# Split of the group-norm statistics between the Vector and Scalar engines, with a reordered prologue, start-up loads and mask transfers

A Trainium2 kernel in raw Bass, reviewed for correctness before it was run.

## The reference

~~~python
import numpy as np
import jax
import jax.numpy as jnp
def _softmax(x, axis=-1):
    return jax.nn.softmax(x, axis=axis)
def _gelu(x):
    return jax.nn.gelu(x, approximate=True)
def _silu(x):
    return jax.nn.silu(x)
def _sigmoid(x):
    return jax.nn.sigmoid(x)
def _layernorm(x, axis=-1, eps=1e-5):
    m = jnp.mean(x, axis=axis, keepdims=True)
    v = jnp.var(x, axis=axis, keepdims=True)
    return (x - m) / jnp.sqrt(v + eps)
def _scatter_add(tgt, idx, src, axis=0):
    return tgt.at[idx].add(src)
def _segment_sum(src, seg, n):
    return jax.ops.segment_sum(src, seg, n)
kernel_name = 'mk_conv_preact_d1_conv_nchw128_7919fc'
def setup_inputs(seed: int = 0):
    np.random.seed(seed)
    _w = jnp.asarray
    def _rec_inputs():
        import jax
        import jax.numpy as jnp
        _gk = jax.random.key(seed)
        x = -0.0002091 + 1 * jax.random.normal(jax.random.fold_in(_gk, 1), (16, 128, 112, 112), jnp.float32)
        return x
    x = _rec_inputs()
    def _L0_conv_setup():
        import jax, jax.numpy as jnp
        import numpy as np
        BLOCK = 4
        KEEP = 2
        def nm_sparsify_last(t, m=BLOCK, n=KEEP):
            shape = t.shape
            b = t.reshape(-1, m)
            a = jnp.abs(b)
            topv, _ = jax.lax.top_k(a, n)
            thr = topv[:, n - 1:n]
            keep = (a >= thr) & (a != 0.0)
            return jnp.where(keep, b, 0.0).reshape(shape)
        def sparsify_input(x):
            xc = jnp.transpose(x, (0, 2, 3, 1))
            xc = nm_sparsify_last(xc)
            return jnp.transpose(xc, (0, 3, 1, 2))
        def sparsify_weight(w):
            wc = jnp.transpose(w, (0, 2, 3, 1))
            wc = nm_sparsify_last(wc)
            return jnp.transpose(wc, (0, 3, 1, 2))
        key = jax.random.key(seed)
        k1, k2, k3 = jax.random.split(key, 3)
        x = jax.random.normal(k1, (16, 128, 112, 112), dtype=jnp.float32)
        weight = jax.random.normal(k2, (128, 128, 3, 3), dtype=jnp.float32) * 0.05
        bias_p = jax.random.normal(k3, (128,), dtype=jnp.float32)
        return {'x': x, 'weight': weight, 'bias_p': bias_p}
    _L0_conv_all = _L0_conv_setup()
    _L0_conv_in = {k: v for k, v in _L0_conv_all.items() if k in ('weight', 'bias_p', )}
    del _L0_conv_all
    return {
        "x": x,
        "L0_conv_weight": _L0_conv_in["weight"],
        "L0_conv_bias_p": _L0_conv_in["bias_p"],
    }
def reference(x, L0_conv_weight, L0_conv_bias_p):
    import jax
    import jax.numpy as jnp
    def _L0_conv_ref(x, weight, bias_p):
        import jax, jax.numpy as jnp
        import numpy as np
        BLOCK = 4
        KEEP = 2
        def nm_sparsify_last(t, m=BLOCK, n=KEEP):
            shape = t.shape
            b = t.reshape(-1, m)
            a = jnp.abs(b)
            topv, _ = jax.lax.top_k(a, n)
            thr = topv[:, n - 1:n]
            keep = (a >= thr) & (a != 0.0)
            return jnp.where(keep, b, 0.0).reshape(shape)
        def sparsify_input(x):
            xc = jnp.transpose(x, (0, 2, 3, 1))
            xc = nm_sparsify_last(xc)
            return jnp.transpose(xc, (0, 3, 1, 2))
        def sparsify_weight(w):
            wc = jnp.transpose(w, (0, 2, 3, 1))
            wc = nm_sparsify_last(wc)
            return jnp.transpose(wc, (0, 3, 1, 2))
        xs = sparsify_input(x)
        ws = sparsify_weight(weight)
        out = jax.lax.conv_general_dilated(xs, ws, window_strides=(1, 1), padding=((1, 1), (1, 1)), lhs_dilation=(1, 1), rhs_dilation=(1, 1), dimension_numbers=('NCHW', 'OIHW', 'NCHW'), feature_group_count=1)
        return out + bias_p[None, :, None, None]
    def _gn(v, G=32, eps=1e-5):
        B_, C_, H_, W_ = v.shape
        g = v.reshape(B_, G, C_ // G, H_, W_)
        m = jnp.mean(g, axis=(2, 3, 4), keepdims=True)
        s = jnp.var(g, axis=(2, 3, 4), keepdims=True)
        return ((g - m) / jnp.sqrt(s + eps)).reshape(v.shape)
    def _ln_c(v, eps=1e-6):
        m = jnp.mean(v, axis=1, keepdims=True)
        s = jnp.var(v, axis=1, keepdims=True)
        return (v - m) / jnp.sqrt(s + eps)
    def _ln_t(v, eps=1e-5):
        m = jnp.mean(v, axis=-1, keepdims=True)
        s = jnp.var(v, axis=-1, keepdims=True)
        return (v - m) / jnp.sqrt(s + eps)
    def _to_tokens(v):
        B_, C_, H_, W_ = v.shape
        return v.reshape(B_, C_, H_ * W_).transpose(0, 2, 1)
    def _from_tokens(t, like):
        B_, C_, H_, W_ = like.shape
        return t.transpose(0, 2, 1).reshape(B_, C_, H_, W_)
    x = x + _L0_conv_ref(_gn(x), L0_conv_weight, L0_conv_bias_p)
    return x
_drawn_inputs = setup_inputs
def setup_inputs(seed=0):
    import zlib
    import numpy as np
    out = dict(_drawn_inputs(seed))
    spreads = {}
    factors = {}
    for name, (base, spread) in spreads.items():
        noise = np.random.default_rng([zlib.crc32(name.encode()), seed]).standard_normal(out[name].shape)
        drawn = base * np.exp(spread * noise) if base else spread * noise
        out[name] = jnp.asarray(drawn.astype(out[name].dtype))
    for name, factor in factors.items():
        out[name] = (out[name] * factor).astype(out[name].dtype)
    return out
~~~

## The kernel before

This version passed the check below.

~~~python
from contextlib import ExitStack
import numpy as np
import concourse.bass as bass
from concourse import mybir
ALU = mybir.AluOpType
ACT = mybir.ActivationFunctionType
F32 = mybir.dt.float32
F16 = mybir.dt.float16
U32 = mybir.dt.uint32
U8 = mybir.dt.uint8
P = 128
IMAGES, H, W = 16, 112, 112
PIX = H * W
BLOCK = 4
GROUPS = P // BLOCK
TAPS = 9
EPS = 1e-5
CHUNKS = 7
CROWS = H // CHUNKS
CPIX = CROWS * W
QUARTERS = P // GROUPS
QPIX = CPIX // QUARTERS
PAIRS = CROWS // 2
QUADS = 2
QROWS = CROWS // QUADS
QP = QROWS // 2
TPIX = QP * W
BN = 448
BNS = CPIX // BN
XSCALE = 128.0
WSCALE = 4096.0
TINY = 2.0 ** -100
MSCALE = 2.0 ** -13
def conv_kernel(nc, x, weight, bias, ident, inject, avg_chan, avg_block, out):
    x_chan = x.rearrange("b c h w -> b c (h w)")
    out_chan = out.rearrange("b c h w -> b c (h w)")
    x_block = x.rearrange("b (g j) h w -> b g j (h w)", j=BLOCK)
    w_rows = weight.rearrange("o c kh kw -> o (c kh kw)")
    bias_col = bias.rearrange("(p a) -> p a", a=1)
    with ExitStack() as ctx:
        def sb(name, shape, dt):
            return ctx.enter_context(nc.sbuf_tensor(name, shape, dt))
        def sem(name):
            return ctx.enter_context(nc.semaphore(name))
        xs = sb("xs", [P, 2, PIX], F32)
        x16 = sb("x16", [P, 2, H + 2, W], F16)
        v16 = sb("v16", [P, 2, 4, 2, PAIRS, W], F16)
        m16 = sb("m16", [P, 2, 2, TPIX], F16)
        xb = sb("xb", [P, BLOCK, QPIX], F32)
        tmp = sb("tmp", [P, BLOCK, QPIX], F32)
        mask_b = sb("mask_b", [P, BLOCK, QPIX], U8)
        mask_c = sb("mask_c", [P, CPIX], U8)
        z = sb("z", [P, CPIX], F32)
        stage = sb("stage", [P, CROWS, W], F32)
        w_hi = sb("w_hi", [P, TAPS, P], F16)
        w_lo = sb("w_lo", [P, TAPS, P], F16)
        w_sum = sb("w_sum", [P, 2, 2, 3, P], F16)
        ident_s = sb("ident_s", [P, P], F16)
        inject_s = sb("inject_s", [P, 2, P], F16)
        avg_c = sb("avg_c", [P, P], F32)
        avg_b = sb("avg_b", [P, P], F32)
        bias_s = sb("bias_s", [P, 1], F32)
        w_pow = sb("w_pow", [P, 4], F32)
        bstat = sb("bstat", [P, CHUNKS * BNS, 6], F32)
        cstat = sb("cstat", [P, 2], F32)
        small = sb("small", [P, 6], F32)
        params = sb("params", [P, 2, 3], F32)
        banks = ctx.enter_context(nc.psum_tensor("banks", [P, 2, 4, 512], F32))
        w_trans = banks[:, :, :, :].rearrange("p a b n -> p (a b) n").bitcast(F16)
        mean_c_ps = banks[:, 0, 3, TPIX:TPIX + 1]
        mean_b_ps = banks[:, 0, 3, TPIX + 1:TPIX + 2]
        var_ps = banks[:, 1, 3, TPIX:TPIX + 1]
        at = [0]
        def weight_space(n, dt=F32):
            words = n if dt == F32 else n // 2
            at[0] += words
            view = xs[:, 1, at[0] - words:at[0]]
            return view if dt == F32 else view.bitcast(dt)
        WN = P * TAPS
        wraw, wabs, wmask, wsp, wlo32 = (weight_space(WN) for _ in range(5))
        wmin, wmax = weight_space(WN // 2), weight_space(WN // 2)
        whr, wlr = weight_space(WN, F16), weight_space(WN, F16)
        outer = weight_space(WN // 3)
        wsum = [[weight_space(WN // 3, F16) for _ in range(2)] for _ in range(2)]
        turned = [(whr.rearrange("o (c t) -> o c t", t=TAPS)[:, :, n], w_hi[:, n, :]) for n in range(TAPS)]
        turned += [(wlr.rearrange("o (c t) -> o c t", t=TAPS)[:, :, n], w_lo[:, n, :]) for n in (0, 1, 2, 6, 7, 8)]
        turned += [(wsum[n][m].rearrange("o (c k) -> o c k", k=3)[:, :, k], w_sum[:, n, m, k, :])
                   for n in range(2) for m in range(2) for k in range(3)]
        WEIGHTS = len(turned)
        consts_in = sem("consts_in")
        x_loaded = [[sem(f"x_loaded{p}{k}") for k in range(CHUNKS)] for p in range(2)]
        stored = [[sem(f"stored{p}{k}") for k in range(CHUNKS)] for p in range(2)]
        xb_loaded = sem("xb_loaded")
        zeroed = sem("zeroed")
        w_step = sem("w_step")
        w_abs_done = sem("w_abs_done")
        w_ready = sem("w_ready")
        w_turned = sem("w_turned")
        w_kept = sem("w_kept")
        bn_done = sem("bn_done")
        chan_stats = sem("chan_stats")
        group_mean = sem("group_mean")
        mean_kept = sem("mean_kept")
        negmean_kept = sem("negmean_kept")
        mean_off = sem("mean_off")
        chan_var = sem("chan_var")
        group_var = sem("group_var")
        var_eps = sem("var_eps")
        root = sem("root")
        inv_root = sem("inv_root")
        root_twice = sem("root_twice")
        inv_twice = sem("inv_twice")
        scale_kept = sem("scale_kept")
        abs_done = sem("abs_done")
        pair_min = sem("pair_min")
        pair_max = sem("pair_max")
        max_of_min = sem("max_of_min")
        min_of_max = sem("min_of_max")
        thr_done = sem("thr_done")
        mask_done = sem("mask_done")
        mask_out_done = sem("mask_out_done")
        mask_moved = sem("mask_moved")
        z_done = sem("z_done")
        hi_done = sem("hi_done")
        lo_done = sem("lo_done")
        v_done = sem("v_done")
        m_done = sem("m_done")
        m_kept = sem("m_kept")
        quad_done = sem("quad_done")
        set_free = sem("set_free")
        stage_free = sem("stage_free")
        mask_dram = nc.dram_tensor("mask_dram", (QUARTERS, P * QPIX), U8).ap()
        mask_out = mask_dram.rearrange("q (g n) -> (q g) n", g=GROUPS)
        mask_in = mask_dram.rearrange("q (p n) -> p q n", n=QPIX)
        block = ctx.enter_context(nc.Block())
        def slots(eng, slot):
            def image(i, p):
                b = 2 * i + p
                for s in range(CHUNKS):
                    slot(i, b, p, s, CHUNKS * b + s)
            with eng.Fori(0, IMAGES // 2 - 1) as i:
                image(i, 0)
                image(i, 1)
            image(IMAGES // 2 - 1, 0)
            image(IMAGES // 2 - 1, 1)
        def exists(c):
            return not isinstance(c, int) or c < IMAGES * CHUNKS
        def ahead(i, p, s, n):
            m = CHUNKS * p + s + n
            return i + m // (2 * CHUNKS), m // CHUNKS % 2, m % CHUNKS
        def pix(k):
            return slice(k * CPIX, (k + 1) * CPIX)
        def rows(part, k):
            return x16[:, part, 1 + k * CROWS:1 + (k + 1) * CROWS, :].rearrange("p h w -> p (h w)")
        @block.sync
        def _(sp):
            def load_block(b, k):
                for q in range(QUARTERS):
                    px = slice(k * CPIX + q * QPIX, k * CPIX + (q + 1) * QPIX)
                    sp.dma_start(xb[GROUPS * q:GROUPS * (q + 1), :, :],
                                 x_block[b, :, :, px]).then_inc(xb_loaded, 16)
            def move_mask(c, following):
                sp.wait_ge(mask_done, c + 1)
                sp.dma_start(mask_out, mask_b[:, :, :].rearrange("p j n -> p (j n)")).then_inc(mask_out_done, 16)
                if following is not None:
                    load_block(*following)
                sp.wait_ge(mask_out_done, 16 * (c + 1))
                sp.dma_start(mask_c[:, :].rearrange("p (q n) -> p q n", q=QUARTERS), mask_in).then_inc(mask_moved, 16)
            sp.dma_start(wraw, w_rows).then_inc(consts_in, 16)
            sp.dma_start(bias_s[:, :], bias_col).then_inc(consts_in, 16)
            sp.dma_start(ident_s[:, :], ident).then_inc(consts_in, 16)
            sp.dma_start(inject_s[:, :, :], inject).then_inc(consts_in, 16)
            sp.dma_start(avg_c[:, :], avg_chan).then_inc(consts_in, 16)
            sp.dma_start(avg_b[:, :], avg_block).then_inc(consts_in, 16)
            load_block(0, 0)
            for c in range(4):
                move_mask(c, (0, c + 1))
            def slot(i, b, p, s, t):
                if exists(t + 4):
                    fi, fp, fk = ahead(i, p, s, 5)
                    move_mask(t + 4, (2 * fi + fp, fk) if exists(t + 5) else None)
            slots(sp, slot)
        @block.gpsimd
        def _(pool):
            for k in range(CHUNKS):
                pool.dma_start(xs[:, 0, pix(k)], x_chan[0, :, pix(k)]).then_inc(x_loaded[0][k], 16)
            nc.gpsimd.memset(x16[:, :, 0, :], 0.0).then_inc(zeroed, 1)
            nc.gpsimd.memset(x16[:, :, H + 1, :], 0.0).then_inc(zeroed, 1)
            pool.wait_ge(w_turned, WEIGHTS)
            for k in range(CHUNKS):
                pool.dma_start(xs[:, 1, pix(k)], x_chan[1, :, pix(k)]).then_inc(x_loaded[1][k], 16)
            def slot(i, b, p, s, t):
                pool.wait_ge(stage_free, t + 2)
                pool.dma_start(out_chan[b, :, pix(s)], xs[:, p, pix(s)]).then_inc(stored[p][s], 16)
                if exists(t + 2 * CHUNKS):
                    pool.wait_ge(stored[p][s], 16 * (i + 1))
                    pool.dma_start(xs[:, p, pix(s)], x_chan[b + 2, :, pix(s)]).then_inc(x_loaded[p][s], 16)
            slots(pool, slot)
            for p in range(2):
                for k in range(CHUNKS):
                    pool.wait_ge(stored[p][k], 16 * (IMAGES // 2))
        @block.scalar
        def _(act):
            def absolute(c, i, p, k):
                act.wait_ge(xb_loaded, 64 * (c + 1))
                if k == 0:
                    act.wait_ge(negmean_kept, 2 * i + p + 1)
                nc.scalar.activation(xb[:, :, :], xb[:, :, :], ACT.Abs, bias=params[:, p, 1:2],
                                     scale=1.0).then_inc(abs_done, 1)
            def high(c, i, p, k):
                act.wait_ge(z_done, c + 1)
                if k == 0:
                    act.wait_ge(scale_kept, 2 * i + p + 1)
                nc.scalar.activation(rows(0, k), z[:, :], ACT.Copy, scale=params[:, p, 2:3]).then_inc(hi_done, 1)
            def square_root(n):
                act.wait_ge(var_eps, n + 1)
                nc.scalar.activation(small[:, 3:4], small[:, 2:3], ACT.Sqrt).then_inc(root, 1)
            def keep_m(t, q):
                act.wait_ge(m_done, QUADS * t + q + 1)
                nc.scalar.activation(m16[:, q, :, :], banks[:, q, 2:4, 0:TPIX], ACT.Copy,
                                     scale=MSCALE).then_inc(m_kept, 1)
            def evacuate(t, q):
                act.wait_ge(quad_done, QUADS * t + q + 1)
                if q == 0:
                    act.wait_ge(stage_free, t + 1)
                dst = stage[:, q * QROWS:(q + 1) * QROWS, :].rearrange("p (r e) w -> p e r w", e=2)
                src = banks[:, q, 0:2, 0:TPIX].rearrange("p e (r w) -> p e r w", w=W)
                nc.scalar.activation(dst, src, ACT.Identity, bias=bias_s[:, 0:1],
                                     scale=w_pow[:, 3:4]).then_inc(set_free, 1)
            act.sem_inc(set_free, 2)
            act.wait_ge(consts_in, 96)
            nc.scalar.activation(wabs, wraw, ACT.Abs).then_inc(w_abs_done, 1)
            square_root(0)
            for c in range(3):
                absolute(c, 0, 0, c)
                high(c, 0, 0, c)
            absolute(3, 0, 0, 3)
            absolute(4, 0, 0, 4)
            def slot(i, b, p, s, t):
                if s == 3 and exists(t + CHUNKS):
                    square_root(b + 1)
                keep_m(t, 0)
                evacuate(t, 0)
                keep_m(t, 1)
                if exists(t + 3):
                    high(t + 3, *ahead(i, p, s, 3))
                evacuate(t, 1)
                if exists(t + 5):
                    absolute(t + 5, *ahead(i, p, s, 5))
            slots(act, slot)
        @block.vector
        def _(dve):
            V = nc.vector
            def stats(i, p, k):
                dve.wait_ge(x_loaded[p][k], 16 * (i + 1))
                for m in range(BNS):
                    px = k * CPIX + m * BN
                    ins = V.bn_stats(out=bstat[:, k * BNS + m, :], in_=xs[:, p, px:px + BN])
                ins.then_inc(bn_done, 1)
            def channel_stats():
                V.bn_aggr(out=cstat[:, :], in_=bstat[:, :, :].rearrange("p a b -> p (a b)")).then_inc(chan_stats, 1)
            def keep_means(n, p):
                dve.wait_ge(group_mean, n + 1)
                V.tensor_copy(params[:, p, 0:1], mean_c_ps).then_inc(mean_kept, 1)
                V.tensor_scalar(params[:, p, 1:2], mean_b_ps, -1.0, None, ALU.mult).then_inc(negmean_kept, 1)
                dve.wait_ge(mean_kept, n + 1)
                V.tensor_tensor(small[:, 0:1], cstat[:, 0:1], params[:, p, 0:1], ALU.subtract).then_inc(mean_off, 1)
                dve.wait_ge(mean_off, n + 1)
                V.scalar_tensor_tensor(out=small[:, 1:2], in0=small[:, 0:1], scalar=small[:, 0:1],
                                       in1=cstat[:, 1:2], op0=ALU.mult, op1=ALU.add).then_inc(chan_var, 1)
            def keep_var(n):
                dve.wait_ge(group_var, n + 1)
                V.tensor_scalar(small[:, 2:3], var_ps, EPS, None, ALU.add).then_inc(var_eps, 1)
            def keep_scale(n, p):
                dve.wait_ge(root, n + 1)
                V.reciprocal(small[:, 4:5], small[:, 3:4]).then_inc(inv_root, 1)
                dve.wait_ge(inv_root, n + 1)
                V.scalar_tensor_tensor(out=small[:, 5:6], in0=small[:, 2:3], scalar=small[:, 4:5],
                                       in1=small[:, 3:4], op0=ALU.mult, op1=ALU.add).then_inc(root_twice, 1)
                dve.wait_ge(root_twice, n + 1)
                V.reciprocal(small[:, 4:5], small[:, 5:6]).then_inc(inv_twice, 1)
                dve.wait_ge(inv_twice, n + 1)
                V.tensor_scalar(params[:, p, 2:3], small[:, 4:5], 2.0 * XSCALE, None, ALU.mult).then_inc(scale_kept, 1)
            def find_mask(c):
                dve.wait_ge(abs_done, c + 1)
                V.tensor_tensor(tmp[:, 0:2, :], xb[:, 0:2, :], xb[:, 2:4, :], ALU.min).then_inc(pair_min, 1)
                V.tensor_tensor(tmp[:, 2:4, :], xb[:, 0:2, :], xb[:, 2:4, :], ALU.max).then_inc(pair_max, 1)
                dve.wait_ge(pair_min, c + 1)
                V.tensor_tensor(tmp[:, 0, :], tmp[:, 0, :], tmp[:, 1, :], ALU.max).then_inc(max_of_min, 1)
                dve.wait_ge(pair_max, c + 1)
                V.tensor_tensor(tmp[:, 2, :], tmp[:, 2, :], tmp[:, 3, :], ALU.min).then_inc(min_of_max, 1)
                dve.wait_ge(max_of_min, c + 1)
                dve.wait_ge(min_of_max, c + 1)
                V.tensor_tensor(tmp[:, 1, :], tmp[:, 0, :], tmp[:, 2, :], ALU.max).then_inc(thr_done, 1)
                dve.wait_ge(thr_done, c + 1)
                V.tensor_tensor(mask_b[:, :, :], xb[:, :, :], tmp[:, 1:2, :].to_broadcast([P, BLOCK, QPIX]),
                                ALU.is_ge).then_inc(mask_done, 1)
            def sparse(c, i, p, k):
                dve.wait_ge(mask_moved, 16 * (c + 1))
                V.scalar_tensor_tensor(out=z[:, :], in0=xs[:, p, pix(k)], scalar=params[:, p, 0:1],
                                       in1=mask_c[:, :], op0=ALU.subtract, op1=ALU.mult).then_inc(z_done, 1)
            def low(c, i, p, k):
                dve.wait_ge(hi_done, c + 1)
                V.scalar_tensor_tensor(out=rows(1, k), in0=z[:, :], scalar=params[:, p, 2:3], in1=rows(0, k),
                                       op0=ALU.mult, op1=ALU.subtract).then_inc(lo_done, 1)
            def combine(c, i, p, k, lows):
                dve.wait_ge(lo_done, lows)
                ring = (p * CHUNKS + k) % 2
                d0, d1, d2, d3 = (x16[:, :, k * CROWS + n:k * CROWS + n + CROWS - 1:2, :] for n in range(4))
                V.tensor_tensor(v16[:, ring, 0], d0, d2, ALU.subtract)
                V.tensor_tensor(v16[:, ring, 1], d1, d2, ALU.add)
                V.tensor_tensor(v16[:, ring, 2], d2, d1, ALU.subtract)
                V.tensor_tensor(v16[:, ring, 3], d3, d1, ALU.subtract).then_inc(v_done, 1)
            def residual(t, k, p):
                dve.wait_ge(set_free, QUADS * (t + 1) + 2)
                V.tensor_tensor(xs[:, p, pix(k)], xs[:, p, pix(k)], stage[:, :, :].rearrange("p h w -> p (h w)"),
                                ALU.add).then_inc(stage_free, 1)
            dve.sem_inc(stage_free, 1)
            steps = [0]
            def step(ins, wait=True):
                steps[0] += 1
                ins.then_inc(w_step, 1)
                if wait:
                    dve.wait_ge(w_step, steps[0])
            def by_four(v):
                return v.rearrange("o (g j t) -> o g j t", j=BLOCK, t=TAPS)
            def by_two(v):
                return v.rearrange("o (g j t) -> o g j t", j=2, t=TAPS)
            def tap_row(v, n):
                return v.rearrange("o (c r k) -> o c r k", r=3, k=3)[:, :, n, :]
            dve.wait_ge(w_abs_done, 1)
            step(V.tensor_tensor(by_two(wmin), by_four(wabs)[:, :, 0:2, :], by_four(wabs)[:, :, 2:4, :], ALU.min))
            step(V.tensor_tensor(by_two(wmax), by_four(wabs)[:, :, 0:2, :], by_four(wabs)[:, :, 2:4, :], ALU.max))
            w_thr, w_min = by_two(wmin)[:, :, 0, :], by_two(wmax)[:, :, 0, :]
            step(V.tensor_tensor(w_thr, w_thr, by_two(wmin)[:, :, 1, :], ALU.max))
            step(V.tensor_tensor(w_min, w_min, by_two(wmax)[:, :, 1, :], ALU.min))
            step(V.tensor_tensor(w_thr, w_thr, w_min, ALU.max))
            for j in range(BLOCK):
                step(V.tensor_tensor(by_four(wmask)[:, :, j, :], by_four(wabs)[:, :, j, :], w_thr, ALU.is_ge),
                     wait=False)
            step(V.tensor_reduce(w_pow[:, 0:1], wabs, mybir.AxisListType.X, ALU.max))
            step(V.tensor_tensor(wsp, wraw, wmask, ALU.mult))
            step(V.tensor_scalar(w_pow[:, 0:1], w_pow[:, 0:1], TINY, None, ALU.max))
            step(V.tensor_scalar(w_pow[:, 1:2].bitcast(U32), w_pow[:, 0:1].bitcast(U32), 0x7F800000, None,
                                 ALU.bitwise_and))
            step(V.reciprocal(w_pow[:, 2:3], w_pow[:, 1:2]))
            step(V.tensor_scalar(w_pow[:, 3:4], w_pow[:, 1:2], 1.0 / (XSCALE * WSCALE), None, ALU.mult))
            step(V.tensor_scalar(wsp, wsp, w_pow[:, 2:3], WSCALE, ALU.mult, ALU.mult))
            step(V.tensor_copy(whr, wsp))
            step(V.tensor_tensor(wlo32, wsp, whr, ALU.subtract))
            step(V.tensor_copy(wlr, wlo32))
            outer3 = outer.rearrange("o (c k) -> o c k", k=3)
            for n, w in enumerate((wsp, wlo32)):
                step(V.tensor_tensor(outer3, tap_row(w, 0), tap_row(w, 2), ALU.add))
                for m, op in enumerate((ALU.add, ALU.subtract)):
                    step(V.tensor_tensor(wsum[n][m].rearrange("o (c k) -> o c k", k=3), outer3, tap_row(w, 1), op))
            dve.sem_inc(w_ready, 1)
            for n, (src, dst) in enumerate(turned):
                dve.wait_ge(w_turned, n + 1)
                V.tensor_copy(dst, w_trans[:, n % 8, 0:P]).then_inc(w_kept, 1)
            for k in range(CHUNKS):
                stats(0, 0, k)
            dve.wait_ge(bn_done, CHUNKS)
            channel_stats()
            keep_means(0, 0)
            keep_var(0)
            keep_scale(0, 0)
            dve.wait_ge(zeroed, 2)
            for c in range(3):
                find_mask(c)
                sparse(c, 0, 0, c)
                low(c, 0, 0, c)
                if c:
                    combine(c - 1, 0, 0, c - 1, c + 1)
            find_mask(3)
            for k in range(12 - CHUNKS):
                stats(0, 1, k)
            def slot(i, b, p, s, t):
                if s == 2 and exists(t + CHUNKS):
                    channel_stats()
                if s == 3 and exists(t + CHUNKS):
                    keep_var(b + 1)
                if exists(t + 3):
                    sparse(t + 3, *ahead(i, p, s, 3))
                if exists(t + 4):
                    find_mask(t + 4)
                if s == 2 and exists(t + CHUNKS):
                    keep_means(b + 1, 1 - p)
                if s == 3 and exists(t + CHUNKS):
                    keep_scale(b + 1, 1 - p)
                if exists(t + 12):
                    stats(*ahead(i, p, s, 12))
                if s == 1 and exists(t + CHUNKS):
                    dve.wait_ge(bn_done, CHUNKS * (b + 2))
                if exists(t + 3):
                    low(t + 3, *ahead(i, p, s, 3))
                if exists(t + 2):
                    dve.wait_ge(quad_done, QUADS * (t + 1))
                    combine(t + 2, *ahead(i, p, s, 2), t + 4 if exists(t + 3) else t + 3)
                residual(t, s, p)
            slots(dve, slot)
        @block.tensor
        def _(pe):
            def mean_products(n):
                pe.wait_ge(chan_stats, n + 1)
                nc.tensor.matmul(mean_c_ps, avg_c[:, :], cstat[:, 0:1], start=True, stop=True)
                nc.tensor.matmul(mean_b_ps, avg_b[:, :], cstat[:, 0:1], start=True, stop=True).then_inc(group_mean, 1)
            def var_product(n):
                pe.wait_ge(chan_var, n + 1)
                nc.tensor.matmul(var_ps, avg_c[:, :], small[:, 1:2], start=True, stop=True).then_inc(group_var, 1)
            def quad(t, p, s, q):
                r0 = s * CROWS + q * QROWS
                ring = (p * CHUNKS + s) % 2
                bank = [banks[:, q, n, 0:TPIX].rearrange("p (r w) -> p r w", w=W) for n in range(4)]
                def product(dst, w, src, dx, **flags):
                    u, v = max(0, -dx), min(W, W - dx)
                    return nc.tensor.matmul(dst[:, :, u:v], w, src[:, :, u + dx:v + dx], **flags)
                def correction(dst, kind, lo_w, hi_w, start, stop=False):
                    for dx in (0, -1, 1):
                        for part, w in ((0, lo_w), (1, hi_w)):
                            ins = product(dst, w(dx), v16[:, ring, kind, part, q * QP:(q + 1) * QP, :], dx,
                                          start=start and dx == 0 and part == 0,
                                          stop=stop and dx == 1 and part == 1)
                    return ins
                pe.wait_ge(set_free, QUADS * t + q + 1)
                for m in range(2):
                    ins = correction(bank[2 + m], 1 + m, lambda dx: w_sum[:, 1, m, dx + 1, :],
                                     lambda dx: w_sum[:, 0, m, dx + 1, :], True, True)
                ins.then_inc(m_done, 1)
                for odd in range(2):
                    for n, (dy, dx) in enumerate(sorted(((dy, dx) for dy in (-1, 0, 1) for dx in (-1, 0, 1)),
                                                        key=lambda d: d != (0, 0))):
                        r = 1 + r0 + odd + dy
                        product(bank[odd], w_hi[:, (dy + 1) * 3 + dx + 1, :], x16[:, 0, r:r + QROWS - 1:2, :], dx,
                                start=n == 0, stop=False)
                    edge = 6 * odd
                    correction(bank[odd], 3 * odd, lambda dx: w_lo[:, edge + dx + 1, :],
                               lambda dx: w_hi[:, edge + dx + 1, :], False)
                pe.wait_ge(m_kept, QUADS * t + q + 1)
                for odd in range(2):
                    for m in range(2):
                        ins = nc.tensor.matmul(banks[:, q, odd, 0:TPIX], inject_s[:, odd & m, :], m16[:, q, m, :],
                                               start=False, stop=m == 1)
                ins.then_inc(quad_done, 1)
            pe.wait_ge(w_ready, 1)
            for n, (src, dst) in enumerate(turned):
                if n >= 8:
                    pe.wait_ge(w_kept, n - 7)
                nc.tensor.transpose(w_trans[:, n % 8, 0:P], src, ident_s[:, :]).then_inc(w_turned, 1)
            pe.wait_ge(w_kept, WEIGHTS)
            mean_products(0)
            var_product(0)
            pe.wait_ge(var_eps, 1)
            def slot(i, b, p, s, t):
                pe.wait_ge(v_done, t + 1)
                more = exists(t + CHUNKS)
                if s == 3 and more:
                    pe.wait_ge(negmean_kept, b + 2)
                quad(t, p, s, 0)
                if s == 2 and more:
                    mean_products(b + 1)
                if s == 3 and more:
                    pe.wait_ge(var_eps, b + 2)
                quad(t, p, s, 1)
                if s == 2 and more:
                    var_product(b + 1)
            slots(pe, slot)
_OUT = (IMAGES, P, H, W)
def kernel(x, L0_conv_weight, L0_conv_bias_p):
    import concourse.bacc as bacc
    from concourse.bass_utils import run_bass_kernel_spmd
    nc = bacc.Bacc("TRN2", target_bir_lowering=False, num_devices=1, dynamic_dma_scratch_size=2048)
    chan, spot = np.arange(P), np.arange(P)
    eye = np.eye(P, dtype=np.float16)
    inject = eye * np.float16(0.5 / MSCALE)
    arrays = {
        "x": np.ascontiguousarray(x),
        "weight": np.ascontiguousarray(L0_conv_weight),
        "bias": np.ascontiguousarray(L0_conv_bias_p),
        "ident": eye,
        "inject": np.stack([inject, -inject], axis=1),
        "avg_chan": ((chan[:, None] // BLOCK == spot[None, :] // BLOCK) / BLOCK).astype(np.float32),
        "avg_block": ((chan[:, None] // BLOCK == spot[None, :] % GROUPS) / BLOCK).astype(np.float32),
    }
    args = [nc.dram_tensor(n, a.shape, mybir.dt.from_np(a.dtype), kind="ExternalInput").ap() for n, a in arrays.items()]
    out = nc.dram_tensor("out", _OUT, F32, kind="ExternalOutput").ap()
    conv_kernel(nc, *args, out)
    r = run_bass_kernel_spmd(nc, [arrays], core_ids=[0])
    return r.results[0]["out"]
~~~

## The change

The change takes load off the Vector engine by letting the Scalar engine compute the statistics of four of the seven chunks of each image. It does so as shifted sums and sums of squares through `accum_out`, and `finish_tuples` turns them into (count, mean, M2) tuples that `bn_aggr` merges with the `bn_stats` tuples. The prologue is rearranged so that weight preparation starts as soon as the weights land, on their own semaphore `w_in`, and overlaps the statistics of image 0. The mask return now goes ahead of the next block load. A single-buffered `m16`, a compact `w_lo` and a smaller DMA scratch make room for `junk`.

~~~diff
--- before.py
+++ after.py
@@ -26,8 +26,9 @@
 QP = QROWS // 2
 TPIX = QP * W
 BN = 448
 BNS = CPIX // BN
+DVE_STATS, ACT_STATS = (0, 4, 6), (1, 2, 3, 5)
 XSCALE = 128.0
 WSCALE = 4096.0
 TINY = 2.0 ** -100
 MSCALE = 2.0 ** -13
@@ -44,25 +45,31 @@
             return ctx.enter_context(nc.semaphore(name))
         xs = sb("xs", [P, 2, PIX], F32)
         x16 = sb("x16", [P, 2, H + 2, W], F16)
         v16 = sb("v16", [P, 2, 4, 2, PAIRS, W], F16)
-        m16 = sb("m16", [P, 2, 2, TPIX], F16)
+        m16 = sb("m16", [P, 2, TPIX], F16)
         xb = sb("xb", [P, BLOCK, QPIX], F32)
         tmp = sb("tmp", [P, BLOCK, QPIX], F32)
         mask_b = sb("mask_b", [P, BLOCK, QPIX], U8)
         mask_c = sb("mask_c", [P, CPIX], U8)
         z = sb("z", [P, CPIX], F32)
         stage = sb("stage", [P, CROWS, W], F32)
         w_hi = sb("w_hi", [P, TAPS, P], F16)
-        w_lo = sb("w_lo", [P, TAPS, P], F16)
+        w_lo = sb("w_lo", [P, 2, 3, P], F16)
         w_sum = sb("w_sum", [P, 2, 2, 3, P], F16)
         ident_s = sb("ident_s", [P, P], F16)
         inject_s = sb("inject_s", [P, 2, P], F16)
         avg_c = sb("avg_c", [P, P], F32)
         avg_b = sb("avg_b", [P, P], F32)
         bias_s = sb("bias_s", [P, 1], F32)
         w_pow = sb("w_pow", [P, 4], F32)
-        bstat = sb("bstat", [P, CHUNKS * BNS, 6], F32)
+        NBN = 2 * BNS * len(DVE_STATS)
+        NACT = len(ACT_STATS)
+        tuples = sb("tuples", [P, NBN + NACT, 3], F32)
+        act_sums = sb("act_sums", [P, 2, NACT], F32)
+        shift = sb("shift", [P, 1], F32)
+        tuple_tmp = sb("tuple_tmp", [P, 2, NACT], F32)
+        junk = sb("junk", [P, CPIX], F16)
         cstat = sb("cstat", [P, 2], F32)
         small = sb("small", [P, 6], F32)
         params = sb("params", [P, 2, 3], F32)
         banks = ctx.enter_context(nc.psum_tensor("banks", [P, 2, 4, 512], F32))
@@ -82,9 +89,10 @@
         whr, wlr = weight_space(WN, F16), weight_space(WN, F16)
         outer = weight_space(WN // 3)
         wsum = [[weight_space(WN // 3, F16) for _ in range(2)] for _ in range(2)]
         turned = [(whr.rearrange("o (c t) -> o c t", t=TAPS)[:, :, n], w_hi[:, n, :]) for n in range(TAPS)]
-        turned += [(wlr.rearrange("o (c t) -> o c t", t=TAPS)[:, :, n], w_lo[:, n, :]) for n in (0, 1, 2, 6, 7, 8)]
+        turned += [(wlr.rearrange("o (c t) -> o c t", t=TAPS)[:, :, n], w_lo[:, n // 6, n % 3, :])
+                   for n in (0, 1, 2, 6, 7, 8)]
         turned += [(wsum[n][m].rearrange("o (c k) -> o c k", k=3)[:, :, k], w_sum[:, n, m, k, :])
                    for n in range(2) for m in range(2) for k in range(3)]
         WEIGHTS = len(turned)
         consts_in = sem("consts_in")
@@ -96,9 +104,16 @@
         w_abs_done = sem("w_abs_done")
         w_ready = sem("w_ready")
         w_turned = sem("w_turned")
         w_kept = sem("w_kept")
+        w_in = sem("w_in")
         bn_done = sem("bn_done")
+        shift_kept = sem("shift_kept")
+        act_summed = sem("act_summed")
+        mean_part = sem("mean_part")
+        square_part = sem("square_part")
+        tuples_done = sem("tuples_done")
+        counts_set = sem("counts_set")
         chan_stats = sem("chan_stats")
         group_mean = sem("group_mean")
         mean_kept = sem("mean_kept")
         negmean_kept = sem("negmean_kept")
@@ -161,13 +176,13 @@
                                  x_block[b, :, :, px]).then_inc(xb_loaded, 16)
             def move_mask(c, following):
                 sp.wait_ge(mask_done, c + 1)
                 sp.dma_start(mask_out, mask_b[:, :, :].rearrange("p j n -> p (j n)")).then_inc(mask_out_done, 16)
+                sp.wait_ge(mask_out_done, 16 * (c + 1))
+                sp.dma_start(mask_c[:, :].rearrange("p (q n) -> p q n", q=QUARTERS), mask_in).then_inc(mask_moved, 16)
                 if following is not None:
                     load_block(*following)
-                sp.wait_ge(mask_out_done, 16 * (c + 1))
-                sp.dma_start(mask_c[:, :].rearrange("p (q n) -> p q n", q=QUARTERS), mask_in).then_inc(mask_moved, 16)
-            sp.dma_start(wraw, w_rows).then_inc(consts_in, 16)
+            sp.dma_start(wraw, w_rows).then_inc(w_in, 16)
             sp.dma_start(bias_s[:, :], bias_col).then_inc(consts_in, 16)
             sp.dma_start(ident_s[:, :], ident).then_inc(consts_in, 16)
             sp.dma_start(inject_s[:, :, :], inject).then_inc(consts_in, 16)
             sp.dma_start(avg_c[:, :], avg_chan).then_inc(consts_in, 16)
@@ -185,8 +200,10 @@
             for k in range(CHUNKS):
                 pool.dma_start(xs[:, 0, pix(k)], x_chan[0, :, pix(k)]).then_inc(x_loaded[0][k], 16)
             nc.gpsimd.memset(x16[:, :, 0, :], 0.0).then_inc(zeroed, 1)
             nc.gpsimd.memset(x16[:, :, H + 1, :], 0.0).then_inc(zeroed, 1)
+            for n in range(NACT):
+                nc.gpsimd.memset(tuples[:, NBN + n, 0:1], float(CPIX)).then_inc(counts_set, 1)
             pool.wait_ge(w_turned, WEIGHTS)
             for k in range(CHUNKS):
                 pool.dma_start(xs[:, 1, pix(k)], x_chan[1, :, pix(k)]).then_inc(x_loaded[1][k], 16)
             def slot(i, b, p, s, t):
@@ -216,9 +233,9 @@
                 act.wait_ge(var_eps, n + 1)
                 nc.scalar.activation(small[:, 3:4], small[:, 2:3], ACT.Sqrt).then_inc(root, 1)
             def keep_m(t, q):
                 act.wait_ge(m_done, QUADS * t + q + 1)
-                nc.scalar.activation(m16[:, q, :, :], banks[:, q, 2:4, 0:TPIX], ACT.Copy,
+                nc.scalar.activation(m16[:, :, :], banks[:, q, 2:4, 0:TPIX], ACT.Copy,
                                      scale=MSCALE).then_inc(m_kept, 1)
             def evacuate(t, q):
                 act.wait_ge(quad_done, QUADS * t + q + 1)
                 if q == 0:
@@ -226,40 +243,80 @@
                 dst = stage[:, q * QROWS:(q + 1) * QROWS, :].rearrange("p (r e) w -> p e r w", e=2)
                 src = banks[:, q, 0:2, 0:TPIX].rearrange("p e (r w) -> p e r w", w=W)
                 nc.scalar.activation(dst, src, ACT.Identity, bias=bias_s[:, 0:1],
                                      scale=w_pow[:, 3:4]).then_inc(set_free, 1)
+            def sums(i, p, k, square):
+                n = ACT_STATS.index(k)
+                if not square:
+                    act.wait_ge(x_loaded[p][k], 16 * (i + 1))
+                    if n == 0:
+                        act.wait_ge(shift_kept, 2 * i + p + 1)
+                nc.scalar.activation(junk[:, :], xs[:, p, pix(k)], ACT.Square if square else ACT.Identity,
+                                     bias=shift[:, 0:1], scale=1.0,
+                                     accum_out=act_sums[:, int(square), n:n + 1]).then_inc(act_summed, 1)
             act.sem_inc(set_free, 2)
-            act.wait_ge(consts_in, 96)
+            act.wait_ge(w_in, 16)
             nc.scalar.activation(wabs, wraw, ACT.Abs).then_inc(w_abs_done, 1)
+            for k in ACT_STATS:
+                sums(0, 0, k, False)
+                sums(0, 0, k, True)
             square_root(0)
             for c in range(3):
                 absolute(c, 0, 0, c)
                 high(c, 0, 0, c)
             absolute(3, 0, 0, 3)
+            for k in ACT_STATS:
+                if k < 12 - CHUNKS:
+                    sums(0, 1, k, False)
+                    sums(0, 1, k, True)
             absolute(4, 0, 0, 4)
+            act.wait_ge(consts_in, 80)
             def slot(i, b, p, s, t):
+                stat = ahead(i, p, s, 12)
+                summed = exists(t + 12) and stat[2] in ACT_STATS
                 if s == 3 and exists(t + CHUNKS):
                     square_root(b + 1)
                 keep_m(t, 0)
                 evacuate(t, 0)
+                if summed:
+                    sums(*stat, False)
                 keep_m(t, 1)
                 if exists(t + 3):
                     high(t + 3, *ahead(i, p, s, 3))
+                if summed:
+                    sums(*stat, True)
                 evacuate(t, 1)
                 if exists(t + 5):
                     absolute(t + 5, *ahead(i, p, s, 5))
             slots(act, slot)
         @block.vector
         def _(dve):
             V = nc.vector
             def stats(i, p, k):
+                if k not in DVE_STATS:
+                    return
                 dve.wait_ge(x_loaded[p][k], 16 * (i + 1))
                 for m in range(BNS):
                     px = k * CPIX + m * BN
-                    ins = V.bn_stats(out=bstat[:, k * BNS + m, :], in_=xs[:, p, px:px + BN])
+                    at = 2 * (DVE_STATS.index(k) * BNS + m)
+                    ins = V.bn_stats(out=tuples[:, at:at + 2, :].rearrange("p a b -> p (a b)"), in_=xs[:, p, px:px + BN])
                 ins.then_inc(bn_done, 1)
+                if k == 0:
+                    dve.wait_ge(bn_done, len(DVE_STATS) * (2 * i + p) + 1)
+                    V.tensor_scalar(shift[:, :], tuples[:, 0, 1:2], -1.0, None, ALU.mult).then_inc(shift_kept, 1)
+            def finish_tuples(n):
+                dve.wait_ge(act_summed, 2 * NACT * (n + 1))
+                V.tensor_scalar(tuple_tmp[:, 0, :], act_sums[:, 0, :], 1.0 / CPIX, None, ALU.mult).then_inc(mean_part, 1)
+                dve.wait_ge(mean_part, n + 1)
+                V.tensor_tensor(tuple_tmp[:, 1, :], act_sums[:, 0, :], tuple_tmp[:, 0, :], ALU.mult).then_inc(square_part, 1)
+                V.tensor_scalar(tuples[:, NBN:, 1], tuple_tmp[:, 0, :], shift[:, 0:1], None, ALU.subtract).then_inc(tuples_done, 1)
+                dve.wait_ge(square_part, n + 1)
+                V.tensor_tensor(tuples[:, NBN:, 2], act_sums[:, 1, :], tuple_tmp[:, 1, :], ALU.subtract).then_inc(tuples_done, 1)
+            def tuples_ready(n):
+                dve.wait_ge(tuples_done, 2 * (n + 1))
+                dve.wait_ge(bn_done, len(DVE_STATS) * (n + 1))
             def channel_stats():
-                V.bn_aggr(out=cstat[:, :], in_=bstat[:, :, :].rearrange("p a b -> p (a b)")).then_inc(chan_stats, 1)
+                V.bn_aggr(out=cstat[:, :], in_=tuples[:, :, :].rearrange("p a b -> p (a b)")).then_inc(chan_stats, 1)
             def keep_means(n, p):
                 dve.wait_ge(group_mean, n + 1)
                 V.tensor_copy(params[:, p, 0:1], mean_c_ps).then_inc(mean_kept, 1)
                 V.tensor_scalar(params[:, p, 1:2], mean_b_ps, -1.0, None, ALU.mult).then_inc(negmean_kept, 1)
@@ -327,72 +384,86 @@
             def by_two(v):
                 return v.rearrange("o (g j t) -> o g j t", j=2, t=TAPS)
             def tap_row(v, n):
                 return v.rearrange("o (c r k) -> o c r k", r=3, k=3)[:, :, n, :]
-            dve.wait_ge(w_abs_done, 1)
-            step(V.tensor_tensor(by_two(wmin), by_four(wabs)[:, :, 0:2, :], by_four(wabs)[:, :, 2:4, :], ALU.min))
-            step(V.tensor_tensor(by_two(wmax), by_four(wabs)[:, :, 0:2, :], by_four(wabs)[:, :, 2:4, :], ALU.max))
             w_thr, w_min = by_two(wmin)[:, :, 0, :], by_two(wmax)[:, :, 0, :]
-            step(V.tensor_tensor(w_thr, w_thr, by_two(wmin)[:, :, 1, :], ALU.max))
-            step(V.tensor_tensor(w_min, w_min, by_two(wmax)[:, :, 1, :], ALU.min))
-            step(V.tensor_tensor(w_thr, w_thr, w_min, ALU.max))
-            for j in range(BLOCK):
-                step(V.tensor_tensor(by_four(wmask)[:, :, j, :], by_four(wabs)[:, :, j, :], w_thr, ALU.is_ge),
+            outer3 = outer.rearrange("o (c k) -> o c k", k=3)
+            def sparse_weights():
+                dve.wait_ge(w_abs_done, 1)
+                step(V.tensor_tensor(by_two(wmin), by_four(wabs)[:, :, 0:2, :], by_four(wabs)[:, :, 2:4, :], ALU.min),
                      wait=False)
-            step(V.tensor_reduce(w_pow[:, 0:1], wabs, mybir.AxisListType.X, ALU.max))
-            step(V.tensor_tensor(wsp, wraw, wmask, ALU.mult))
-            step(V.tensor_scalar(w_pow[:, 0:1], w_pow[:, 0:1], TINY, None, ALU.max))
-            step(V.tensor_scalar(w_pow[:, 1:2].bitcast(U32), w_pow[:, 0:1].bitcast(U32), 0x7F800000, None,
-                                 ALU.bitwise_and))
-            step(V.reciprocal(w_pow[:, 2:3], w_pow[:, 1:2]))
-            step(V.tensor_scalar(w_pow[:, 3:4], w_pow[:, 1:2], 1.0 / (XSCALE * WSCALE), None, ALU.mult))
-            step(V.tensor_scalar(wsp, wsp, w_pow[:, 2:3], WSCALE, ALU.mult, ALU.mult))
-            step(V.tensor_copy(whr, wsp))
-            step(V.tensor_tensor(wlo32, wsp, whr, ALU.subtract))
-            step(V.tensor_copy(wlr, wlo32))
-            outer3 = outer.rearrange("o (c k) -> o c k", k=3)
-            for n, w in enumerate((wsp, wlo32)):
-                step(V.tensor_tensor(outer3, tap_row(w, 0), tap_row(w, 2), ALU.add))
-                for m, op in enumerate((ALU.add, ALU.subtract)):
-                    step(V.tensor_tensor(wsum[n][m].rearrange("o (c k) -> o c k", k=3), outer3, tap_row(w, 1), op))
-            dve.sem_inc(w_ready, 1)
-            for n, (src, dst) in enumerate(turned):
-                dve.wait_ge(w_turned, n + 1)
-                V.tensor_copy(dst, w_trans[:, n % 8, 0:P]).then_inc(w_kept, 1)
-            for k in range(CHUNKS):
-                stats(0, 0, k)
-            dve.wait_ge(bn_done, CHUNKS)
+                step(V.tensor_tensor(by_two(wmax), by_four(wabs)[:, :, 0:2, :], by_four(wabs)[:, :, 2:4, :], ALU.max))
+                step(V.tensor_tensor(w_thr, w_thr, by_two(wmin)[:, :, 1, :], ALU.max), wait=False)
+                step(V.tensor_tensor(w_min, w_min, by_two(wmax)[:, :, 1, :], ALU.min))
+                step(V.tensor_tensor(w_thr, w_thr, w_min, ALU.max))
+                for j in range(BLOCK):
+                    step(V.tensor_tensor(by_four(wmask)[:, :, j, :], by_four(wabs)[:, :, j, :], w_thr, ALU.is_ge),
+                         wait=False)
+                step(V.tensor_reduce(w_pow[:, 0:1], wabs, mybir.AxisListType.X, ALU.max))
+                step(V.tensor_tensor(wsp, wraw, wmask, ALU.mult), wait=False)
+                step(V.tensor_scalar(w_pow[:, 0:1], w_pow[:, 0:1], TINY, None, ALU.max))
+                step(V.tensor_scalar(w_pow[:, 1:2].bitcast(U32), w_pow[:, 0:1].bitcast(U32), 0x7F800000, None,
+                                     ALU.bitwise_and))
+                step(V.reciprocal(w_pow[:, 2:3], w_pow[:, 1:2]), wait=False)
+                step(V.tensor_scalar(w_pow[:, 3:4], w_pow[:, 1:2], 1.0 / (XSCALE * WSCALE), None, ALU.mult))
+            def split_weights():
+                step(V.tensor_scalar(wsp, wsp, w_pow[:, 2:3], WSCALE, ALU.mult, ALU.mult))
+                step(V.tensor_copy(whr, wsp))
+                step(V.tensor_tensor(wlo32, wsp, whr, ALU.subtract))
+                step(V.tensor_copy(wlr, wlo32), wait=False)
+                for n, w in enumerate((wsp, wlo32)):
+                    step(V.tensor_tensor(outer3, tap_row(w, 0), tap_row(w, 2), ALU.add))
+                    for m, op in enumerate((ALU.add, ALU.subtract)):
+                        step(V.tensor_tensor(wsum[n][m].rearrange("o (c k) -> o c k", k=3), outer3, tap_row(w, 1), op),
+                             wait=m == 1)
+                dve.sem_inc(w_ready, 1)
+            def turn_weights():
+                for n, (src, dst) in enumerate(turned):
+                    dve.wait_ge(w_turned, n + 1)
+                    V.tensor_copy(dst, w_trans[:, n % 8, 0:P]).then_inc(w_kept, 1)
+            stats(0, 0, 0)
+            sparse_weights()
+            stats(0, 0, 4)
+            split_weights()
+            stats(0, 0, 6)
+            finish_tuples(0)
+            dve.wait_ge(counts_set, NACT)
+            tuples_ready(0)
+            turn_weights()
             channel_stats()
             keep_means(0, 0)
             keep_var(0)
             keep_scale(0, 0)
             dve.wait_ge(zeroed, 2)
             for c in range(3):
                 find_mask(c)
+                if c == 0:
+                    stats(0, 1, 0)
+                if c == 1:
+                    stats(0, 1, 4)
                 sparse(c, 0, 0, c)
                 low(c, 0, 0, c)
                 if c:
                     combine(c - 1, 0, 0, c - 1, c + 1)
             find_mask(3)
-            for k in range(12 - CHUNKS):
-                stats(0, 1, k)
             def slot(i, b, p, s, t):
                 if s == 2 and exists(t + CHUNKS):
-                    channel_stats()
+                    finish_tuples(b + 1)
+                    tuples_ready(b + 1)
                 if s == 3 and exists(t + CHUNKS):
                     keep_var(b + 1)
                 if exists(t + 3):
                     sparse(t + 3, *ahead(i, p, s, 3))
+                if s == 2 and exists(t + CHUNKS):
+                    channel_stats()
                 if exists(t + 4):
                     find_mask(t + 4)
                 if s == 2 and exists(t + CHUNKS):
                     keep_means(b + 1, 1 - p)
                 if s == 3 and exists(t + CHUNKS):
                     keep_scale(b + 1, 1 - p)
                 if exists(t + 12):
                     stats(*ahead(i, p, s, 12))
-                if s == 1 and exists(t + CHUNKS):
-                    dve.wait_ge(bn_done, CHUNKS * (b + 2))
                 if exists(t + 3):
                     low(t + 3, *ahead(i, p, s, 3))
                 if exists(t + 2):
                     dve.wait_ge(quad_done, QUADS * (t + 1))
@@ -432,15 +503,14 @@
                                                         key=lambda d: d != (0, 0))):
                         r = 1 + r0 + odd + dy
                         product(bank[odd], w_hi[:, (dy + 1) * 3 + dx + 1, :], x16[:, 0, r:r + QROWS - 1:2, :], dx,
                                 start=n == 0, stop=False)
-                    edge = 6 * odd
-                    correction(bank[odd], 3 * odd, lambda dx: w_lo[:, edge + dx + 1, :],
-                               lambda dx: w_hi[:, edge + dx + 1, :], False)
+                    correction(bank[odd], 3 * odd, lambda dx: w_lo[:, odd, dx + 1, :],
+                               lambda dx: w_hi[:, 6 * odd + dx + 1, :], False)
                 pe.wait_ge(m_kept, QUADS * t + q + 1)
                 for odd in range(2):
                     for m in range(2):
-                        ins = nc.tensor.matmul(banks[:, q, odd, 0:TPIX], inject_s[:, odd & m, :], m16[:, q, m, :],
+                        ins = nc.tensor.matmul(banks[:, q, odd, 0:TPIX], inject_s[:, odd & m, :], m16[:, m, :],
                                                start=False, stop=m == 1)
                 ins.then_inc(quad_done, 1)
             pe.wait_ge(w_ready, 1)
             for n, (src, dst) in enumerate(turned):
@@ -468,9 +538,9 @@
 _OUT = (IMAGES, P, H, W)
 def kernel(x, L0_conv_weight, L0_conv_bias_p):
     import concourse.bacc as bacc
     from concourse.bass_utils import run_bass_kernel_spmd
-    nc = bacc.Bacc("TRN2", target_bir_lowering=False, num_devices=1, dynamic_dma_scratch_size=2048)
+    nc = bacc.Bacc("TRN2", target_bir_lowering=False, num_devices=1, dynamic_dma_scratch_size=1024)
     chan, spot = np.arange(P), np.arange(P)
     eye = np.eye(P, dtype=np.float16)
     inject = eye * np.float16(0.5 / MSCALE)
     arrays = {
~~~

## The check

The check is the build for the chip, then a run in the instruction-level simulator with its race detector on. The run must end, and the outputs must be finite and agree with the reference within bounds. The ways it can end:

A. it passes
B. a data race: two accesses to the same memory (SBUF, PSUM or DRAM) that nothing orders, a PSUM bank conflict among them
C. a semaphore race: a wait that different increments can meet, or an increment or clear that is not ordered with a wait and can change what the wait sees
D. deadlock or hang: instructions wait on each other for ever, whether the build finds the cycle, the simulator stops, or the run times out
E. NaN or inf turns up in an output or on the way
F. wrong values: finite, but they differ from the reference by more than the check allows
G. a read of memory that was never written or still holds another tile's data, or an access out of bounds
H. the build refuses the kernel: no space, an operand or instruction that the hardware rules do not allow, or a check of the builder such as low-precision accumulation
I. the chip stops the program with an error

## The review, before the run

**Start-up constants: least trust.** Before the change, ACT ran `act.wait_ge(consts_in, 96)` ahead of the `wabs` activation. Every later step inherited that wait: `w_abs_done`, then the DVE weight steps, then `w_ready`, then PE.

Now ACT waits only `act.wait_ge(w_in, 16)` before `wabs`. `act.wait_ge(consts_in, 80)` sits after `absolute(4, 0, 0, 4)`, at the end of ACT's prologue. No other engine waits on `consts_in`.

- **`ident_s`**: written by an SP DMA. It is read by `nc.tensor.transpose(w_trans[:, n % 8, 0:P], src, ident_s[:, :])` after only `pe.wait_ge(w_ready, 1)`. The chain behind `w_ready` is DVE steps, `w_abs_done`, `w_in`, `x_loaded[0][0]` and `x_loaded[0][4]`. None of these covers the `ident_s` DMA.
- **Queue order does not help.** The weight DMA is issued first, so its completion says nothing about later DMAs. The Trainium skill's DMA page says only the full completion count of a DMA shows that its data landed.
- **`avg_c`, `avg_b`**: read by `mean_products(0)` after `w_kept` and `chan_stats`. The chain adds `act_summed`, `tuples_done` and `counts_set`, again without `consts_in`. `xb_loaded` is first waited on by ACT after `square_root(0)`, which itself needs these products.
- **`inject_s`, `bias_s`**: covered. The first injection waits on `m_kept`, which comes from ACT after the 80, and the bias is read on ACT after it.

In simulated time the small DMAs probably land long before the transposes, so values would be right. The write and the read are nevertheless unordered, which a race detector based on ordering reports.

**`act_sums`, `shift` (single buffers).** ACT waits on `shift_kept` at its first chunk of each image. DVE writes the next shift in `stats(…, 0)`, after `finish_tuples` and `tuples_ready` of the previous image. At s=2 the order is finish b+1, aggregate, `keep_means`, then stats of b+2 chunk 0. Safe.

**Counts.**
- `act_summed` rises 8 per image. Image 1 gets 6 in the prologue and 2 in slot 0, and the wait is 8(n+1).
- `bn_done` rises 3 per image. The shift waits on 3(2i+p)+1 and the tuples on 3(n+1).
- In the tail, t=98 and 99 supply chunks 5 and 6 of image 15, and t=100 finishes it. All agree.

**`tuples`.** The next image overwrites them after `keep_means` waits `group_mean`, which PE gives after `chan_stats`. The Pool counts are covered by `counts_set`. The column-1 and column-2 writes touch other bytes.

**`m16` single buffer.** `keep_m(t,1)` follows `evacuate(t,0)`, which waits `quad_done` of the injections that read it. The next slot is likewise covered by `evacuate(t,1)`. Safe.

**`junk`.** Consecutive ACT writes overlap with no wait between them. They are on one in-order engine and nothing reads the buffer. A small doubt.

**Weight steps with `wait=False`.** Each unwaited result is disjoint from its neighbour, and the next cumulative `w_step` wait covers it before use. `w_lo` maps `n // 6, n % 3` to `odd, dx + 1` correctly.

**Mask path.** `load_block` now follows the mask return. `xb` is free at `mask_done`. `mask_c` is free because `find_mask(c+1)` follows `sparse(c)` on DVE. No cycle.

**PSUM.** The mean and variance columns keep their guards: `negmean_kept` and `var_eps` before the s=3 quads. Safe.

**Deadlock.** At s=3, ACT waits for a shift that DVE produced at s=2. At s=2, DVE waits for ACT's slot-0 sums, already behind `set_free` from slot 1. No cycle found.

**Space.** Tensors total about 226,912 bytes per partition, plus 1,024 of scratch and some padding, against 229,376. This fits. A 7,168-byte-per-partition Pool DMA needs about nine descriptors per engine and side, within a 1 KiB ring.

**Numerics.** Mean = S/1792 − shift and M2 = Q − S²/1792. The shift keeps cancellation small and the sums are fp32. This relies on `bn_aggr` weighting by count (224 against 1792).

Chances: A 7%, B 84%, C 1%, D 1%, E 1%, F 2%, G 1%, H 3%, I 0%.
Forecast: B.

## The result

The version failed with a data race.

~~~text
RaceCondition: Single-core race (core 0)
WRITE(junk) without proper synchronization with prior op WRITE(junk) which is Activation instruction #2, but this WRITE is only synchronized with Activation instructions through #0.
Prior Instruction I-874 : ACT Activation wait:S[shift_kept]>=1 out=[dt.float16@junk_set:[[1792, 128], [1, 1792]], dt.float32@act_sums_set:[[8, 128], [1, 1]]] in=[dt.float32@xs_set+1792:[[25088, 128], [1, 1792]], dt.float32@shift_set:[[1, 128], [1, 1]], 1, 0] func=ActivationFunctionType.Identity  update:S[act_summed]++1
Current Instruction I-875 : ACT Activation out=[dt.float16@junk_set:[[1792, 128], [1, 1792]], dt.float32@act_sums_set+4:[[8, 128], [1, 1]]] in=[dt.float32@xs_set+1792:[[25088, 128], [1, 1792]], dt.float32@shift_set:[[1, 128], [1, 1]], 1, 0] func=ActivationFunctionType.Square  update:S[act_summed]++1
~~~

## The repair

A later version passed the same check. Against the failing version:

~~~diff
--- before.py
+++ after.py
@@ -250,6 +250,9 @@
                     act.wait_ge(x_loaded[p][k], 16 * (i + 1))
                     if n == 0:
                         act.wait_ge(shift_kept, 2 * i + p + 1)
+                before = 2 * (NACT * (2 * i + p) + n) + int(square)
+                if not isinstance(before, int) or before > 0:
+                    act.wait_ge(act_summed, before)
                 nc.scalar.activation(junk[:, :], xs[:, p, pix(k)], ACT.Square if square else ACT.Identity,
                                      bias=shift[:, 0:1], scale=1.0,
                                      accum_out=act_sums[:, int(square), n:n + 1]).then_inc(act_summed, 1)
@@ -512,6 +515,7 @@
                         ins = nc.tensor.matmul(banks[:, q, odd, 0:TPIX], inject_s[:, odd & m, :], m16[:, m, :],
                                                start=False, stop=m == 1)
                 ins.then_inc(quad_done, 1)
+            pe.wait_ge(consts_in, 80)
             pe.wait_ge(w_ready, 1)
             for n, (src, dst) in enumerate(turned):
                 if n >= 8:
~~~

## Which parts matter

Each of these was run through the same check:

- only the part of the repair at lines 253 to 253 (from `nc.scalar.activation(junk[:, :], xs[:, p, pix(k)], ACT.Square if squar`) of the failing version: failed with a data race ("RaceCondition: Single-core race (core 0) / READ(ident_s) without proper synchronization with prior op WRITE(ident_s) that updates consts_in to 32, but this READ only waited on consts_in >= 0. The prior op is SDMA packets on HWDGE queue of SP (qSPDynamicHW) engines 0,1,2,3,4,5,6,7,8,9,10,11,12,13,14,15 (#2 on engine 0). / Prior Instruction I-54 :  SP DMACopy out=[dt.float16@ident_s_set:[[128, 128], [1, 128]]] in=[dt.float16@ident_set:[[128, 128], [1, 128]]] queue=qSPDynamicHW mode=Copy oob_is_err=True cce_op=AluOpType.bypass single_packet=False ant_dge_pr")
- only the part of the repair at lines 515 to 515 (from `pe.wait_ge(w_ready, 1)`) of the failing version: failed with a data race, as before

## Why

**The fault the tool reports.** The new helper `sums` writes its elementwise result to one scratch buffer: `nc.scalar.activation(junk[:, :], xs[:, p, pix(k)], ...)`. Each chunk calls it twice, once with Identity and once with Square. In the prologue the two calls are adjacent: `sums(0, 0, k, False)` then `sums(0, 0, k, True)`. The waits inside `sums` stand under `if not square:`, so the Square waits for nothing.

The two instructions can be identified from the message.
- I-874 waits `shift_kept>=1`, so 2i + p + 1 = 1 and the image is 0. It reads `xs_set+1792`, which is chunk 1, the first of `ACT_STATS`. It writes `act_sums_set` at offset 0, the Identity sum with n = 0.
- I-875 reads the same chunk and writes `act_sums_set+4`. The row holds 2 × `NACT` = 8 values, so offset 4 is the Square sum with n = 0. Its printed line has no wait.

The accumulator outputs are disjoint, but both instructions write all 1792 fp16 elements of `junk`. The prior write is ACT instruction #2, and the current one is "only synchronized with Activation instructions through #0". Nothing has waited for the first write to complete, and issue order on one engine does not count as synchronisation here. That is the reported write-after-write race.

**A second race behind it.** The weight load moved from `consts_in` to `w_in`, and ACT's early `act.wait_ge(consts_in, 96)` became a late `act.wait_ge(consts_in, 80)`. The old wait had stood ahead of `w_abs_done`, and through it ahead of `w_ready`. PE now reaches `nc.tensor.transpose(..., ident_s[:, :])` after `w_ready` alone. The DMAs on `consts_in` run bias, then `ident_s`, so the identity's count is 32. The run with only the `sums` repair reports exactly that: the `ident_s` DMA updates `consts_in` to 32, "but this READ only waited on consts_in >= 0".

**The repair.**
- `before = 2 * (NACT * (2 * i + p) + n) + int(square)` with `act.wait_ge(act_summed, before)` cures the first race. Only `sums` increments `act_summed`, once per call, and the calls run in the order image, n, square. So `before` is the number of `sums` instructions already issued. The Square of I-875 gets `before` = 1 and waits for I-874, and the next chunk's Identity gets 2. In slot 0, chunk 5 of image 1 gets 2 × (4 + 3) = 14: eight for image 0 and six for image 1, all issued in the prologue. The first call has `before` = 0 and skips the wait. Inside the loop `i` is not an int, so the wait is always emitted.
- `pe.wait_ge(consts_in, 80)` cures the second race. The semaphore receives five DMAs of 16, so 80 means all have landed. The wait precedes every PE read of `ident_s`, `avg_c`, `avg_b` and `inject_s`.

Both are real orderings. The first protects bytes that nothing reads.

The runs of parts decide that both are needed. The `sums` wait alone fails on `ident_s`. The `consts_in` wait alone fails with a data race "as before".

The repair leaves the tuple arithmetic, single-buffered `m16`, compact `w_lo`, unwaited weight steps, reordered mask transfer and smaller scratch as they were. The repaired version passes with them.

**Not settled.** Whether later pairs of `sums` inside the slots would also have been reported is not run. Nor is whether `avg_c` and `avg_b` would have been reported once `ident_s` alone was ordered.

## On a chip

By the code, the reported race on `junk` does no harm: nothing reads the buffer and the two accumulator outputs are disjoint, so only the checker objects. The second race could do harm, since the DMA page of the Trainium skill takes only the full completion count as proof that data landed, and a transpose that reads `ident_s` early would corrupt the weights. Whether that would happen in practice is not shown.

## The review in hindsight

The letter was right, and the place named as least trusted is a real race: the run with only the `sums` repair reports `ident_s` unordered with its DMA, as the review derived from the lost `consts_in` wait. The step that decided it was following the old wait through `w_abs_done` and `w_ready` to PE, and finding that nothing in the new chain covers `ident_s`.

It was not the first failure, though. The review saw the first one and let it go: "Consecutive ACT writes overlap with no wait between them. They are on one in-order engine and nothing reads the buffer. A small doubt." It let program order on one engine and the lack of a reader outweigh the missing wait.

The code hinted otherwise. Two same-engine overlaps elsewhere are fenced. `find_mask` waits `pair_min` before it overwrites `tmp[:, 0, :]`, and the weight steps wait on DVE's own `w_step` before `outer3` is written again. `sums` has no such fence, and its first `junk` writes do not stand behind `w_ready`, as the transposes do.

## What to carry to other kernels

A scratch output that nobody reads is still a write: where the Scalar engine wrote it twice in a row here, this race detector wanted a completion wait between the writes, and program order did not count. When a load moves to its own semaphore or a wait moves later, list every engine that was covered through the old wait and check that each reader still waits until its own DMA has landed; on a semaphore that several DMAs in flight share, a count short of their total does not show that. A reported race can hide another, so check the remaining unordered accesses after the first one is fixed.
